# A change to a kernel

A Trainium2 kernel in raw Bass. Each change is traced through the code before it is run; then its result is given, and at the end why.

## The kernel

This version passes the check below. Parts that the changes do not touch are left out, as marked.

~~~python
from contextlib import ExitStack
import numpy as np
import concourse.bass as bass
from concourse import mybir
ALU = mybir.AluOpType
ACT = mybir.ActivationFunctionType
AX = mybir.AxisListType
DVE = mybir.EngineType.DVE
PE = mybir.EngineType.PE
ACT_ENGINE = mybir.EngineType.Activation
F32 = mybir.dt.float32
BF16 = mybir.dt.bfloat16
I32 = mybir.dt.int32
# ... lines 14 to 19 stand in the diff
class Step:
    def __init__(self, k, u, unroll, total):
        self.k, self.u, self.unroll, self.total = k, u, unroll, total
    def back(self, d):
        return Step(self.k, self.u - d, self.unroll, self.total)
    @property
    def n(self):
        return self.k * self.unroll + self.u
    def real(self):
        return not isinstance(self.k, int) or 0 <= self.n < self.total
    def first(self, count):
        return isinstance(self.k, int) and self.n < count
    def slot(self, ring):
        return self.u % ring
    def turn(self, ring):
        return self.k * (self.unroll // ring) + self.u // ring
def run(eng, total, unroll, lag, body):
    head = min(-(-(lag + max(unroll, 4)) // unroll), total // unroll)
    tail = total // unroll
    def turn(k, steps):
        for u in range(steps):
            body(Step(k, u, unroll, total))
    for k in range(head):
        turn(k, unroll)
    if tail > head:
        with eng.Fori(head, tail) as k:
            turn(k, unroll)
    for k in range(tail, -(-(total + lag) // unroll)):
        turn(k, min(unroll, total + lag - k * unroll))
def gnn_kernel(nc, x, src, dst, edge_attr_64, edge_weight, w1, b1, w2, b2, ln_w, ln_b, wq, bq, wk, bk,
               wv, bv, wo, bo, gate, W, a_l, a_r, out):
    N, H = x.shape
    E, RBF = edge_attr_64.shape
    NH0 = 8
    HD0 = H // NH0
    _, NH1, HD1 = a_l.shape
    HE = HD1 + 1
    NT = -(-N // P)
    NLAST = N - (NT - 1) * P
    COLS = 16
    NBLK = -(-E // (P * COLS))
    CC = NBLK * COLS
    REST = E - (NBLK - 1) * P * COLS
    RP, RR = REST // COLS, REST % COLS
    QUADS = CC // 4
    GJ = 2
    GE = GJ * P
    NG = (E + NT * (GE - 1)) // GE
    NG = -(-NG // 4) * 4
    NS = NG * GE
    MINUSED = -(-E // GE)
    REC = H + 4
    KVX = 3 * H
    HR = NH1 * HE
# ... lines 74 to 79 stand in the diff
    row1_dram = nc.dram_tensor("node_row1", [N, ROW1], F32, kind="Internal").ap()
    with ExitStack() as ctx:
        def sb(name, shape, dt=F32):
            return ctx.enter_context(nc.sbuf_tensor(name, shape, dt))
        def sem(name):
            return ctx.enter_context(nc.semaphore(name))
        iota1 = sb("iota1", [P, P])
        iota_g = sb("iota_g", [P, NG])
        row_no = sb("row_no", [P, 1])
        ident = sb("ident", [P, P])
        ident_b = sb("ident_b", [P, P], BF16)
        upper = sb("upper", [P, P])
        ones = sb("ones", [P, P])
# ... lines 93 to 107 left out
        hq = sb("hq", [P, NT, H])
# ... lines 109 to 112 left out
        work = sb("work", [P, NT * CC + NT * CC // 2])
        oh = work[:, NT * CC:].bitcast(BF16).rearrange("p (b c) -> p b c", b=NT)
        rank = work[:, 0:NT * CC].rearrange("p (b c) -> p b c", b=NT)
# ... lines 116 to 123 stand in the diff
        cnt = sb("cnt", [P, NT])
        tot_i = sb("tot_i", [P, NT], I32)
        nch = sb("nch", [P, NT])
        gend = sb("gend", [P, NT])
        off = sb("off", [P, NT])
# ... lines 129 to 135 stand in the diff
        at = [0]
        def carve(n):
            v = arena[:, at[0]:at[0] + n]
            at[0] += n
            assert at[0] <= arena_n, at[0]
            return v
        rbf = carve(2 * COLS * RBF).rearrange("p (s c n) -> p s c n", s=2, c=COLS)
        rbfT = carve(2 * 2 * P).rearrange("p (s c e) -> p s c e", s=2, c=2)
        hidT = carve(2 * 4 * 2 * P).rearrange("p (s m h e) -> p s m h e", s=2, m=2, h=2)
        rows_at = at[0]
# ... lines 146 to 153 left out
        at[0] = rows_at
# ... lines 155 to 158 left out
        at[0] = 0
# ... lines 160 to 163 left out
        prod = carve(GJ * H).rearrange("p (c n) -> p c n", c=GJ)
        msgP = carve(2 * GJ * H).rearrange("p (s c n) -> p s c n", s=2, c=GJ)
        msgA = carve(2 * GJ * H).rearrange("p (s c n) -> p s c n", s=2, c=GJ)
        at[0] = 0
        aT = carve(2 * H).rearrange("p (s c e) -> p s c e", s=2, c=2)
        h2 = carve(2 * H).rearrange("p (s n) -> p s n", s=2)
        isnan = carve(2 * H).bitcast(I32).rearrange("p (s n) -> p s n", s=2)
        zeros = carve(H)
        row1 = carve(4 * HR).rearrange("p (s n) -> p s n", s=4)
        hrp = carve(NT * (ROW1 - HR)).rearrange("p (t n) -> p t n", t=NT)
# ... lines 174 to 183 stand in the diff
        behind = NT * (H + NH1 * HE)
        oneh = work[:, behind:behind + 8 * GJ * P].rearrange("p (s c n) -> p s c n", s=8, c=GJ)
        behind += 8 * GJ * P
        onehT = work[:, behind:behind + 2 * GJ * P].rearrange("p (s c n) -> p s c n", s=2, c=GJ)
        away = sb("away", [P, 2, GJ, P])
        sc = sb("sc", [P, 2, GJ, NH0])
        smax = sb("smax", [P, 2, GJ])
        pe_ = sb("pe_", [P, 2, GJ, NH0])
# ... lines 192 to 209 stand in the diff
                S[name] = sem(name)
            return S[name]
        block = ctx.enter_context(nc.Block())
        def alone(eng):
            eng.sem_inc(s("waited_" + ("pool" if eng is nc.gpsimd else "dve")), 1)
        def tiles_of(eng, k, lag, count=8):
            _, values = nc.values_load_multi_w_load_instructions(
# ... lines 217 to 222 stand in the diff
            r = st.slot(8)
            return kvx_low[:, r, :, :] if r < 4 else kvx_high[:, r - 4, :, :]
        def row_bc(v, n):
            return v.partition_broadcast(P)
        @block.sync
        def _(sp):
# ... lines 229 to 253 left out
            for half in range(2):
                sp.dma_start(w1_sb[half * RBF:(half + 1) * RBF, :], w1[:, :]).then_inc(s("w_in"), 16)
# ... lines 256 to 258 left out
            sp.wait_ge(s("const"), 3)
            sp.dma_start(rec_dram[MINUSED * GE:NS, :].rearrange("(g p j) n -> p g (j n)", p=P, j=GJ),
                         zrows[:, :].unsqueeze(1).to_broadcast([P, NG - MINUSED, GJ * REC])).then_inc(s("zeroed"), 16)
# ... lines 262 to 269 left out
            def store_kvx(st):
# ... lines 271 to 273 left out
                rows = NLAST if isinstance(i, int) and i == NT - 1 else P
# ... lines 275 to 319 left out
        def _(pool):
# ... lines 321 to 344 left out
            def affine(st):
# ... lines 346 to 349 left out
                pool.tensor_tensor(xn, xn, lnw_bc[:, :], ALU.mult).then_inc(s("xn_w"), 1)
                pool.wait_ge(s("xn_w"), i + 1)
                alone(pool)
                pool.tensor_tensor(xn, xn, lnb_bc[:, :], ALU.add).then_inc(s("xn_ready"), 1)
# ... lines 354 to 372 left out
            for r in range(4):
                pool.wait_ge(s(f"scattered{r}"), 16 * 4 * (QUADS // 4))
            def gather0(st):
# ... lines 376 to 379 left out
                alone(pool)
                for j in range(GJ):
                    pool.indirect_dma_start(
                        kvx_g(st)[:, j, :], None, kvx_dram[:, :],
                        bass.IndirectOffsetOnAxis(ap=idxB[:, st.slot(8), j:j + 1], axis=0)).then_inc(
                            s(f"kvx_in{st.slot(8)}"), 16)
            run(pool, NG, 8, 0, gather0)
# ... lines 387 to 394 stand in the diff
                    s("row1_fill"), 1)
            pool.memset(zeros, 0.0).then_inc(s("row1_fill"), 1)
            def products(st):
                i, r = st.n, st.slot(2)
                if not st.first(2):
                    pool.wait_ge(s("hl_ready"), i - 1)
                pool.wait_ge(s("row1_ready"), i + 1)
                alone(pool)
                pool.tensor_tensor(hal[:, r, :].rearrange("p (h d) -> p h d", d=HD1), heads_of(row1, st),
                                   al_bc[:, :].rearrange("p (h d) -> p h d", d=HD1), ALU.mult).then_inc(s("hal"), 1)
            run(pool, NT, 4, 0, lambda st: products(st) if st.real() else None)
            for r in range(4):
# ... lines 407 to 435 stand in the diff
            act.activation(rstd[:, :], rstd[:, :], ACT.Sqrt).then_inc(s("std"), 1)
            act.wait_ge(s("nmr"), 1)
            def relu_h(st):
                i = st.n
                act.activation(hq[:, bass.ds(i, 1), :].rearrange("p a n -> p (a n)"),
                               xs[:, bass.ds(i, 1), :].rearrange("p a n -> p (a n)"), ACT.Relu,
                               bias=nmr[:, bass.ds(i, 1)], scale=rstd[:, bass.ds(i, 1)]).then_inc(s("h_ready"), 1)
            run(act, NT, 5, 0, relu_h)
# ... lines 444 to 446 left out
            def node0(st):
# ... lines 448 to 454 left out
                if st.real():
                    i, r = st.n, st.slot(4)
                    if not st.first(4):
                        act.wait_ge(s(f"kvx_out{r}"), 16 * st.turn(4))
                    act.activation(kvx_st[:, r, 2 * H:3 * H], hq[:, bass.ds(i, 1), :].rearrange("p a n -> p (a n)"),
                                   ACT.Identity, bias=nmr[:, bass.ds(i, 1)], scale=rstd[:, bass.ds(i, 1)]).then_inc(
# ... lines 461 to 463 left out
            def mlp(st):
                if st.real():
                    if not st.first(4):
                        act.wait_ge(s(f"scattered{st.slot(4)}"), 64 * st.turn(4))
                    act.copy(idxA[:, st.slot(4), :], pos_i[:, bass.ds(st.n * 4, 4)]).then_inc(s("idxA_ready"), 1)
                c = st.back(2)
                st = st.back(1)
                if st.real():
# ... lines 472 to 474 left out
                    for m in range(2):
                        bank = 1 + 2 * st.slot(2)
                        act.activation(hidT[:, st.slot(2), m, :, :], ps[:, bank:bank + 2, m * 256:m * 256 + 256],
                                       ACT.Silu, bias=b1_sb[:, m:m + 1]).then_inc(s("hidT"), 1)
                if c.real():
                    act.wait_ge(s("metaA_ready"), c.n + 1)
                    for t in range(2):
                        act.wait_ge(s("recA_ready"), 2 * c.n + t + 1)
                        for i in (2 * t, 2 * t + 1):
                            row = recA[:, c.slot(4), i, :]
                            ins = act.activation(row[:, 0:H], row[:, 0:H], ACT.Copy, scale=row[:, H:H + 1])
                    ins.then_inc(s("rows_cut"), 1)
            run(act, QUADS, 4, 2, mlp)
            def one_hot_away(st, src_ready, away_ready):
                act.wait_ge(src_ready, st.n + 1)
                for j in range(GJ):
                    act.activation(away[:, st.slot(2), j, :], iota1[:, :], ACT.Abs, bias=srcB[:, st.slot(8), j:j + 1],
                                   scale=-1.0).then_inc(away_ready, 1)
            def one_hot_near(st, away_ready, made, used):
                act.wait_ge(away_ready, 2 * st.n + 2)
                if not st.first(8):
                    act.wait_ge(used, st.n - 7)
                act.activation(oneh[:, st.slot(8), :, :], away[:, st.slot(2), :, :], ACT.Relu, bias=1.0,
                               scale=-1.0).then_inc(made, 1)
            def layer0(f):
# ... lines 500 to 510 left out
                if e.real():
# ... lines 512 to 515 left out
                    for j in range(GJ):
                        ins = act.activation(pe_[:, r, j, :], sc[:, r, j, :], ACT.Exp, bias=smax[:, r, j:j + 1],
# ... lines 518 to 523 left out
                if c.real():
# ... lines 525 to 528 left out
                    act.copy(onehT[:, r, :, :], tr[r].rearrange("p (c e) -> p c e", c=GJ)).then_inc(s("onehT0"), 1)
                a = st.back(3)
                if a.real():
                    act.wait_ge(s("qk_sum"), a.n + 1)
                    for j in range(GJ):
                        v = sc[:, a.slot(2), j, :]
                        ins = act.activation(v, v, ACT.Copy, scale=recB[:, a.slot(8), j, H + 3:H + 4])
                    ins.then_inc(s("qk_cut"), 1)
# ... lines 537 to 547 left out
            def node1(st):
                if st.real():
# ... lines 550 to 552 left out
                    act.activation(h2[:, r, :], xs[:, bass.ds(i, 1), :].rearrange("p a n -> p (a n)"), ACT.Relu,
                                   bias=nmr[:, bass.ds(i, 1)], scale=rstd[:, bass.ds(i, 1)]).then_inc(s("h2"), 1)
                b = st.back(1)
                if b.real():
# ... lines 557 to 559 left out
                    act.copy(aT[:, b.slot(2), :, :], tr[b.slot(2)].rearrange(
                        "p (c e) -> p c e", c=2)).then_inc(s("h2T"), 1)
                c = st.back(2)
                if c.real():
                    act.wait_ge(s("w_mm"), c.n + 1)
                    if not c.first(4):
                        act.wait_ge(s(f"row1_out{c.slot(4)}"), 16 * c.turn(4))
                        act.wait_ge(s("hl_ready"), c.n - 3)
                    act.copy(heads_of(row1, c), ps[:, 1 + c.slot(2), 0:H].rearrange("p (h d) -> p h d", d=HD1)).then_inc(
# ... lines 569 to 626 stand in the diff
            def link(ins):
                made[0] += 1
                ins.then_inc(s("chain"), 1)
                dve.wait_ge(s("chain"), made[0])
            dve.wait_ge(s("iota"), 3)
# ... lines 632 to 637 stand in the diff
                dve.wait_ge(s("row_stats"), turn * NT)
                for i in range(NT):
                    ins = dve.bn_aggr(mv[:, i, :], st6[:, i, :])
                link(ins)
            def stats(turn, source, ready):
# ... lines 643 to 646 left out
                run(dve, NT, 5, 0, one)
                aggregate(turn)
            def rstds(n):
                dve.tensor_scalar(rstd[:, :], mv[:, :, 1], EPS, None, ALU.add).then_inc(s("var"), 1)
                dve.wait_ge(s("std"), n)
                link(dve.reciprocal(rstd[:, :], rstd[:, :]))
                dve.scalar_tensor_tensor(nmr[:, :], mv[:, :, 0], -1.0, rstd[:, :], ALU.mult, ALU.mult).then_inc(
# ... lines 654 to 656 left out
            dve.wait_ge(s("const"), 3)
# ... lines 658 to 660 left out
            dve.tensor_scalar(meta_in[:, :, 1], part_i[:, :], 1.0, None, ALU.add).then_inc(s("meta_in"), 1)
            dve.tensor_copy(meta_in[:, :, 2], dst_i[:, :]).then_inc(s("meta_in"), 1)
            dve.tensor_copy(meta_in[:, :, 0], cut_in[:, :]).then_inc(s("meta_in"), 1)
            dve.tensor_scalar(meta_in[:, :, 3], cut_in[:, :], float(HD0) ** -0.5, None, ALU.mult).then_inc(s("meta_in"), 1)
            for b in range(NT):
                ins = dve.tensor_scalar(oh[:, b, :], tile_f[:, :], float(b), None, ALU.is_equal)
# ... lines 667 to 670 left out
            for b in range(NT):
                ins = dve.tensor_tensor_scan(rank[:, b, :], oh[:, b, :], oh[:, b, :], 0.0, ALU.add, ALU.max)
# ... lines 673 to 823 left out
            def node2(st):
                a, b = st, st.back(1)
                if a.real():
                    row, nan = heads_of(row1, a), isnan[:, a.slot(2), :].rearrange("p (h d) -> p h d", d=HD1)
                    dve.wait_ge(s("h2c"), a.n + 1)
                    dve.tensor_tensor(nan, row, row, ALU.not_equal).then_inc(s("isnan"), 1)
                if b.real():
                    r = b.slot(2)
                    dve.wait_ge(s("row1_ready"), b.n + 1)
                    dve.tensor_tensor(har[:, r, :].rearrange("p (h d) -> p h d", d=HD1), heads_of(row1, b),
                                      ar_bc[:, :].rearrange("p (h d) -> p h d", d=HD1), ALU.mult).then_inc(s("har"), 1)
# ... lines 835 to 839 left out
                if b.real():
                    dve.wait_ge(s("har"), b.n + 1)
                    dve.reduce_sum(hrp[:, bass.ds(b.n, 1), 0:NH1].rearrange("p a n -> p (a n)"),
                                   har[:, r, :].rearrange("p (h d) -> p h d", d=HD1), axis=AX.X).then_inc(
                                       s("hr_ready"), 1)
                    dve.wait_ge(s("hal"), b.n + 1)
                    dve.reduce_sum(tile(hl, b.n), hal[:, r, :].rearrange("p (h d) -> p h d", d=HD1),
                                   axis=AX.X).then_inc(s("hl_ready"), 1)
            dve.wait_ge(s("row1_fill"), 5)
            run(dve, NT, 4, 1, node2)
            dve.wait_ge(s("hl_ready"), NT)
            dve.wait_ge(s("acc1_zero"), 3)
            dve.wait_ge(s("hr_ready"), NT)
            parts = hrp[:, :, NH1:ROW1 - HR].bitcast(BF16)
            left = hrp[:, :, 0:NH1]
            for part in range(3):
                piece = parts[:, :, part * NH1:(part + 1) * NH1]
                link(dve.tensor_copy(piece, left))
                if part < 2:
# ... lines 859 to 932 stand in the diff
            link(dve.reciprocal(den[:, :, :], den[:, :, :]))
            def finish(st):
                i = st.n
                for h in range(NH1):
                    cols = slice(h * HD1, (h + 1) * HD1)
                    ins = dve.scalar_tensor_tensor(tile(xs, i)[:, cols], tile(acc1, i)[:, h * HE:h * HE + HD1],
                                                   tile(den, i)[:, h:h + 1], tile(xs, i)[:, cols], ALU.mult, ALU.add)
                ins.then_inc(s("out_ready"), 1)
            run(dve, NT, 5, 0, finish)
        @block.tensor
        def _(pe):
            def transposes(r, a, b, done):
                pe.transpose(tr[r][:, 0:P], a, ident[:, :])
                pe.transpose(tr[r][:, P:2 * P], b, ident[:, :]).then_inc(done, 1)
            pe.wait_ge(s("ident"), 3)
            pe.wait_ge(s("cnt_ready"), 1)
            pe.wait_ge(s("const"), 3)
            pe.matmul(ps[:, 5, 0:NT], ones[:, :], cnt[:, :], start=True, stop=True)
            pe.matmul(ps[:, 5, NT:2 * NT], upper[:, :], cnt[:, :], start=True, stop=True).then_inc(s("cnt_mm"), 1)
            pe.wait_ge(s("w_in"), 16 * 19)
            def node0(st):
# ... lines 954 to 961 left out
                if st.real():
# ... lines 963 to 968 left out
                    for c in range(2):
                        ins = pe.matmul(ps[:, 3 + r, 0:H], xnT[:, r, c, :], wqkv[:, c, 2 * H:3 * H],
# ... lines 971 to 974 left out
            def mlp8(k2, u):
                st = Step(k2, u, 8, QUADS)
                q = st
                if q.real():
                    n, r = q.n, q.slot(2)
                    par, qq = u // 4 % 2, u % 4
                    if qq == 0:
                        last = isinstance(k2, int) and n == QUADS - 4
# ... lines 983 to 1020 left out
            def one_hot_T(st, made, copied, done):
                n, r, r8 = st.n, st.slot(2), st.slot(8)
                pe.wait_ge(made, n + 1)
                if not st.first(2):
                    pe.wait_ge(copied, n - 1)
                transposes(r, oneh[:, r8, 0, :], oneh[:, r8, 1, :], done)
            def layer0(st):
# ... lines 1028 to 1033 left out
                if c.real():
# ... lines 1035 to 1041 left out
                    for j in range(GJ):
                        ins = pe.matmul(ps[:, 3 + r, 0:H], oneh[:, r8, j, :], msgA[:, r, j, :], start=False,
# ... lines 1044 to 1046 left out
                if b.real():
# ... lines 1048 to 1052 left out
                    for j in range(GJ):
                        ins = pe.matmul(ps[:, 1 + r, j * H:(j + 1) * H], onehT[:, r, j, :],
                                        hq[:, bass.ds(t, 1), :].rearrange("p a n -> p (a n)"), start=True, stop=True)
                    ins.then_inc(s("qe_ready"), 1)
            q_tiles = {}
            run(pe, NG, 8, 7, layer0)
            pe.wait_ge(s("acc0_done"), NG)
            def proj(src_of, tr_ready, copied, tr_done, w, mm_done, bank_free):
                def body(st):
# ... lines 1062 to 1070 left out
                    if st.real():
# ... lines 1072 to 1075 left out
                        for c in range(2):
                            ins = pe.matmul(ps[:, 1 + r, 0:H], aT[:, r, c, :], w[:, c, :], start=c == 0,
                                            stop=c == 1)
                        ins.then_inc(mm_done, 1)
# ... lines 1080 to 1084 left out
                return acc0[:, i, 0:P], acc0[:, i, P:2 * P]
            body = proj(transpose_acc, None, s("aT"), s("a_tr"), wo_sb, s("wo_mm"), s("x1"))
            for i in range(NT + 1):
                body(Step(i // 2, i % 2, 2, NT))
# ... lines 1089 to 1143 stand in the diff
    with eng.Fori(1, total // 8 - 1) as k:
        for u in range(8):
            body(k, u)
# ... lines 1147 to 1165 left out
~~~

## The check

Each version is built for the chip and then run in the instruction-level simulator with its race detector on. The run must end, and the outputs must be finite and agree with the reference within bounds. A version can fail by a data race, a semaphore race, a deadlock, NaN or inf, wrong values, a read of memory that it has not written, or a refusal by the build. The simulator fills memory that was never written with NaN and refuses most reads of bytes that still belong to an earlier tile. The race detector takes semaphore waits and drains, with what follows from them, as order. Queue order serves between TensorE's matmuls and transposes, except in the row-tile case below; on another engine it does not order a compute instruction's write after an earlier compute instruction's read, whatever the distance. It also counts as data races, when nothing orders them, two engines on one PSUM bank and 32-partition quadrant, reads included; two matmuls from different row tiles of one tiling mode into one bank and quadrant; and two Pool instructions in which different Q7 cores both read or both write the same 16 partitions, the cores being counted from each operand's start partition. A wait on an engine's compute instruction covers its earlier compute instructions. Most reads of SBUF or PSUM bytes last written under another tensor's name are refused, padding included.

## Change 1, to the kernel above

~~~diff
--- before.py
+++ after.py
@@ -14,6 +14,8 @@
 P = 128
 EPS = 1e-5
 BIG = 2.0 ** 100
+NEW = 2.0 ** 110
+FAR = 2.0 ** 120
 SLOPE = 0.2
 TINY = 1e-16
 AHEAD = 2
@@ -74,6 +76,10 @@
     HP = HR + NH1
     ROW1 = HP + 3 * NH1 // 2
     SKIP = 65536.0
+    BG = 4
+    NB = NG // BG
+    ME = BG + 2
+    PARTS = 3 * NH1
     assert NS < SKIP and N < NT * P and QUADS % 8 == 0 and NT % 5 == 0 and NT % 4 == 1
     rec_dram = nc.dram_tensor("sorted_edges", [NS + NT * GE, REC], F32, kind="Internal").ap()
     kvx_dram = nc.dram_tensor("node_kvx", [N, KVX], F32, kind="Internal").ap()
@@ -116,8 +122,6 @@
         acc0 = work[:, 0:NT * H].rearrange("p (t n) -> p t n", t=NT)
         acc1 = work[:, NT * H:NT * (H + NH1 * HE)].rearrange("p (t n) -> p t n", t=NT)
         hl = sb("hl", [P, NT, NH1])
-        hrmax = sb("hrmax", [P, NT, NH1])
-        mrun = sb("mrun", [P, NT, NH1])
         den = sb("den", [P, NT, NH1])
         tile_f = sb("tile_f", [P, CC])
         pos_i = sb("pos_i", [P, CC], I32)
@@ -129,7 +133,7 @@
         zg_f = sb("zg_f", [P, 3 * NT])
         zg_i = sb("zg_i", [P, NT], I32)
         gt_f = sb("gt_f", [P, NG])
-        gt_i = sb("gt_i", [P, 8 + NG + 8], I32)
+        gt_i = sb("gt_i", [P, 8 + NG + 24], I32)
         meta_s = sb("meta_s", [P, NG, GJ, 2])
         arena_n = 13056
         arena = sb("arena", [P, arena_n])
@@ -174,10 +178,17 @@
         hr_rest = carve(2 * NT * NH1).rearrange("p (s t n) -> p s t n", s=2, t=NT)
         hal = carve(2 * H).rearrange("p (s n) -> p s n", s=2)
         har = carve(2 * H).rearrange("p (s n) -> p s n", s=2)
-        row1_g = carve(8 * GJ * ROW1).rearrange("p (s c n) -> p s c n", s=8, c=GJ)
+        at[0] = 0
+        row1_g = carve(16 * GJ * ROW1).rearrange("p (s c n) -> p s c n", s=16, c=GJ)
         msg1 = carve(2 * GJ * NH1 * HE).rearrange("p (s c n) -> p s c n", s=2, c=GJ)
-        pen = carve(2 * GJ * P // 2).bitcast(BF16).rearrange("p (s n) -> p s n", s=2)
-        onehT4 = carve(4 * GJ * P).rearrange("p (s c n) -> p s c n", s=4, c=GJ)
+        pen = carve(4 * GJ * P // 2).bitcast(BF16).rearrange("p (s n) -> p s n", s=4)
+        hrT = carve(4 * GJ * P // 2).bitcast(BF16).rearrange("p (s n) -> p s n", s=4)
+        fresh = carve(NB * NH1 * ME).rearrange("p (b h e) -> p b h e", b=NB, h=NH1)
+        hq_flat = hq.rearrange("p t n -> p (t n)")
+        oneh1 = hq_flat[:, 0:16 * GJ * P].rearrange("p (s c n) -> p s c n", s=16, c=GJ)
+        onehT8 = hq_flat[:, 16 * GJ * P:24 * GJ * P].rearrange("p (s c n) -> p s c n", s=8, c=GJ)
+        other = hq_flat[:, 24 * GJ * P:24 * GJ * P + NG]
+        assert 24 * GJ * P + NG <= NT * H
         idxA = sb("idxA", [P, 4, 4], I32)
         idxB = sb("idxB", [P, 8, GJ], I32)
         srcB = sb("srcB", [P, 8, GJ])
@@ -192,18 +203,24 @@
         psum_ = sb("psum_", [P, 2, GJ])
         prec = sb("prec", [P, GJ])
         attn = sb("attn", [P, GJ, NH0])
-        gmax = sb("gmax", [P, GJ, NH1])
-        zz = sb("zz", [P, NH1])
-        hm = sb("hm", [P, 4, 2 * NH1])
-        mdiff = sb("mdiff", [P, 8, NH1])
-        mscale = sb("mscale", [P, 8, NH1])
-        ez = sb("ez", [P, GJ, NH1])
-        el = sb("el", [P, GJ, NH1])
-        es = sb("es", [P, GJ, NH1])
-        em = sb("em", [P, 2, GJ, NH1])
-        ew = sb("ew", [P, 2, GJ, NH1])
+        gmx = sb("gmx", [P, 2, NH1, ME])
+        mfw = sb("mfw", [P, NH1, ME])
+        zz = sb("zz", [P, BG + 1, NH1])
+        hmx = sb("hmx", [P, 2, 2, BG + 1, NH1])
+        mdiff = sb("mdiff", [P, 2, NH1])
+        mscale = sb("mscale", [P, 2, NH1])
+        ez = sb("ez", [P, BG * GJ, NH1])
+        el = sb("el", [P, BG * GJ, NH1])
+        es = sb("es", [P, BG * GJ, NH1])
+        em = sb("em", [P, 2, BG * GJ, NH1])
+        ew = sb("ew", [P, 2, BG * GJ, NH1])
+        idxC = sb("idxC", [P, 4, BG, GJ], I32)
+        srcC = sb("srcC", [P, 4, BG, GJ])
+        selcol = sb("selcol", [P, NH1])
+        sel = sb("sel", [P, NH1, P], BF16)
         ps = ctx.enter_context(nc.psum_tensor("ps", [P, 8, 512], F32))
         tr = (ps[:, 0, 0:2 * P], ps[:, 7, 0:2 * P])
+        trh = (ps[0:PARTS, 0, 2 * P:4 * P], ps[0:PARTS, 7, 2 * P:4 * P])
         S = {}
         def s(name):
             if name not in S:
@@ -217,6 +234,17 @@
                 gt_i[0:1, bass.ds(k * 8 + (8 - lag), count)], engines=(eng,), min_val=0, max_val=NT - 1,
                 skip_runtime_bounds_check_because="the table's values are bounded by the minimum with NT - 1")
             return values
+        def tiles16(eng, k, lag, half):
+            _, values = nc.values_load_multi_w_load_instructions(
+                gt_i[0:1, bass.ds(k * 16 + (8 - lag + 8 * half), 8)], engines=(eng,), min_val=0, max_val=NT - 1,
+                skip_runtime_bounds_check_because="the table's values are bounded by the minimum with NT - 1")
+            return values
+        def rows_in(r):
+            return s(f"kvx_in{r}") if r < 8 else s(f"rec_in{r - 8}")
+        def rows_base(r):
+            return (32 if r < 8 else 16) * (NG // 8)
+        def batch(st):
+            return Step(st.k, st.u // BG, 16 // BG, NB)
         def heads_of(rows, st):
             return rows[:, st.slot(4), :].rearrange("p (h d) -> p h d", d=HE)[:, :, 0:HD1]
         def kvx_g(st):
@@ -387,8 +415,8 @@
             pool.wait_ge(s("msgA_ready"), NG)
             pool.wait_ge(s("msgP_ready"), NG)
             pool.memset(acc1[:, :, :], 0.0).then_inc(s("acc1_zero"), 1)
-            pool.memset(hrmax[:, :, :], -BIG).then_inc(s("acc1_zero"), 1)
-            pool.memset(mrun[:, :, :], -BIG).then_inc(s("acc1_zero"), 1)
+            pool.memset(gmx[:, :, :, 0:1], -BIG).then_inc(s("acc1_zero"), 1)
+            pool.memset(gmx[:, :, :, 1:2], -FAR).then_inc(s("acc1_zero"), 1)
             pool.wait_ge(s("acc0_done"), NG)
             for r in range(4):
                 pool.memset(row1[:, r, :].rearrange("p (h d) -> p h d", d=HE)[:, :, HD1:HE], 1.0).then_inc(
@@ -407,29 +435,19 @@
                 pool.wait_ge(s(f"row1_out{r}"), 16 * ((NT - r + 3) // 4))
             pool.wait_ge(s("hr_out"), 32)
             def gather1(st):
-                c = st.back(7)
-                if c.real():
-                    pool.wait_ge(s("exp1"), c.n + 1)
-                    if not c.first(2):
-                        pool.wait_ge(s("agg1_ready"), c.n - 1)
-                    alone(pool)
-                    pool.tensor_tensor(msg1[:, c.slot(2), 1, :].rearrange("p (h d) -> p h d", d=HE),
-                                       row1_g[:, c.slot(8), 1, 0:HR].rearrange("p (h d) -> p h d", d=HE),
-                                       ew[:, c.slot(2), 1, :].unsqueeze(2).to_broadcast([P, NH1, HE]),
-                                       ALU.mult).then_inc(s("msg1b_ready"), 1)
                 if not st.real():
                     return
-                pool.wait_ge(s("idxC_ready"), st.n + 1)
-                if not st.first(8):
-                    pool.wait_ge(s("msg1_ready"), st.n - 7)
-                    pool.wait_ge(s("msg1b_ready"), st.n - 7)
+                if st.u % BG == 0:
+                    pool.wait_ge(s("idxC_ready"), batch(st).n + 1)
+                if not st.first(16):
+                    pool.wait_ge(s("msg1_ready"), st.n - 15)
                 alone(pool)
                 for j in range(GJ):
                     pool.indirect_dma_start(
-                        row1_g[:, st.slot(8), j, :], None, row1_dram[:, :],
-                        bass.IndirectOffsetOnAxis(ap=idxB[:, st.slot(8), j:j + 1], axis=0)).then_inc(
-                            s(f"row1_in{st.slot(8)}"), 16)
-            run(pool, NG, 8, 7, gather1)
+                        row1_g[:, st.slot(16), j, :], None, row1_dram[:, :],
+                        bass.IndirectOffsetOnAxis(ap=idxC[:, batch(st).slot(4), st.u % BG, j:j + 1], axis=0)).then_inc(
+                            rows_in(st.slot(16)), 16)
+            run(pool, NG, 16, 0, gather1)
         @block.scalar
         def _(act):
             act.wait_ge(s("var"), 1)
@@ -569,58 +587,68 @@
                         s("h2c"), 1)
             run(act, NT, 4, 2, node1)
             act.wait_ge(s("meta_s"), NG)
-            act.wait_ge(s("acc1_zero"), 3)
+            act.wait_ge(s("row1_ready"), NT)
+            act.wait_ge(s("hl_ready"), NT)
             act_tiles = {}
+            def indices(f):
+                if not f.first(4):
+                    act.wait_ge(s("hrT_mm"), BG * f.n - 3 * BG)
+                m = meta_s[:, bass.ds(f.n * BG, BG), :, :]
+                act.copy(idxC[:, f.slot(4), :, :], m[:, :, :, 1]).then_inc(s("idxC_ready"), 1)
+                act.copy(srcC[:, f.slot(4), :, :], m[:, :, :, 0]).then_inc(s("srcC_ready"), 1)
+            for i in range(2):
+                indices(Step(0, i, 4, NB))
             def layer1(st):
-                if st.real():
-                    r = st.slot(8)
-                    if not st.first(8):
-                        act.wait_ge(s(f"row1_in{r}"), 32 * st.turn(8))
-                    m = meta_s[:, bass.ds(st.n, 1), :, :].rearrange("p a c n -> p (a c) n")
-                    act.copy(idxB[:, r, :], m[:, :, 1]).then_inc(s("idxC_ready"), 1)
-                    act.copy(srcB[:, r, :], m[:, :, 0]).then_inc(s("srcC_ready"), 1)
-                e = st.back(6)
-                if e.real():
-                    act.wait_ge(s("em"), e.n + 1)
-                    if not e.first(2):
-                        act.wait_ge(s("msg1_ready"), e.n - 1)
-                        act.wait_ge(s("msg1b_ready"), e.n - 1)
-                    r = e.slot(2)
-                    act.activation(ew[:, r, :, :], em[:, r, :, :], ACT.Exp).then_inc(s("exp1"), 1)
-                if st.real():
-                    one_hot_away(st, s("srcC_ready"), s("away1"))
-                if st.u == 0:
-                    act_tiles[8] = tiles_of(ACT_ENGINE, st.k, 8)
-                d = st.back(8)
-                if d.real():
-                    act.wait_ge(s("mscale"), d.n + 1)
-                    if not d.first(1):
-                        act.wait_ge(s("acc1_done"), d.n)
-                    for h in range(NH1):
-                        v = acc1[:, bass.ds(act_tiles[8][st.u], 1), h * HE:(h + 1) * HE].rearrange("p a n -> p (a n)")
-                        ins = act.activation(v, v, ACT.Copy, scale=mscale[:, d.slot(8), h:h + 1])
-                    ins.then_inc(s("acc1_scaled"), 1)
-                if st.real():
-                    one_hot_near(st, s("away1"), s("oneh1"), s("agg1_ready"))
-                e = st.back(6)
-                if e.real():
-                    act.wait_ge(s("mdiff"), e.n + 1)
-                    if not e.first(8):
-                        act.wait_ge(s("acc1_scaled"), e.n - 7)
-                    act.activation(mscale[:, e.slot(8), :], mdiff[:, e.slot(8), :], ACT.Exp).then_inc(
-                        s("mscale"), 1)
+                g, b = st.u % BG, batch(st)
+                if g == 0:
+                    f = b.back(-2)
+                    if f.real():
+                        indices(f)
+                    e = b.back(2)
+                    if e.real():
+                        r = e.slot(2)
+                        act.wait_ge(s("em"), e.n + 1)
+                        if not e.first(2):
+                            act.wait_ge(s("msg1_ready"), BG * e.n - BG)
+                        act.activation(ew[:, r, :, :], em[:, r, :, :], ACT.Exp).then_inc(s("exp1"), 1)
+                        act.wait_ge(s("mdiff"), e.n + 1)
+                        if not e.first(2):
+                            act.wait_ge(s("acc1_scaled"), e.n - 1)
+                        act.activation(mscale[:, r, :], mdiff[:, r, :], ACT.Exp).then_inc(s("mscale"), 1)
+                if st.u % 8 == 0:
+                    act_tiles[0] = tiles16(ACT_ENGINE, st.k, 0, st.u // 8)
+                if st.real():
+                    own = hl[:, bass.ds(act_tiles[0][st.u % 8], 1), :]
+                    if g == 0:
+                        if not b.first(2):
+                            act.wait_ge(s("hm_mm"), b.n - 1)
+                        act.copy(hmx[:, b.slot(2), 0, 0:2, :], own.to_broadcast([P, 2, NH1])).then_inc(s("hl_set"), 1)
+                    else:
+                        act.copy(hmx[:, b.slot(2), 0, 1 + g, :], own.rearrange("p a n -> p (a n)")).then_inc(
+                            s("hl_set"), 1)
+                    act.wait_ge(s("srcC_ready"), b.n + 1)
+                    for j in range(GJ):
+                        act.activation(away[:, st.slot(2), j, :], iota1[:, :], ACT.Abs,
+                                       bias=srcC[:, b.slot(4), g, j:j + 1], scale=-1.0).then_inc(s("away1"), 1)
+                    act.wait_ge(s("away1"), 2 * st.n + 2)
+                    if not st.first(16):
+                        act.wait_ge(s("agg1_ready"), st.n - 15)
+                    act.activation(oneh1[:, st.slot(16), :, :], away[:, st.slot(2), :, :], ACT.Relu, bias=1.0,
+                                   scale=-1.0).then_inc(s("oneh1"), 1)
                 c = st.back(1)
                 if c.real():
                     r = c.slot(2)
                     act.wait_ge(s("oneh_tr1"), c.n + 1)
-                    if not c.first(2):
-                        act.wait_ge(s("hr_mm"), 2 * c.n - 2)
-                    act.activation(pen[:, r, :], tr[r], ACT.Copy, bias=-BIG, scale=BIG).then_inc(s("pen"), 1)
                     if not c.first(4):
-                        act.wait_ge(s("hm_mm"), c.n - 3)
-                    act.copy(onehT4[:, c.slot(4), :, :], tr[r].rearrange("p (c e) -> p c e", c=GJ)).then_inc(
+                        act.wait_ge(s("hr_mm"), c.n - 3)
+                    act.activation(pen[:, c.slot(4), :], tr[r], ACT.Copy, bias=-BIG, scale=BIG).then_inc(s("pen"), 1)
+                    if not c.first(8):
+                        act.wait_ge(s("hm_mm"), batch(c).n - 1)
+                    act.copy(onehT8[:, c.slot(8), :, :], tr[r].rearrange("p (c e) -> p c e", c=GJ)).then_inc(
                         s("onehT1"), 1)
-            run(act, NG, 8, 8, layer1)
+                    act.wait_ge(s("hrT_mm"), c.n + 1)
+                    act.copy(hrT[0:PARTS, c.slot(4), :], trh[r]).then_inc(s("hrT"), 1)
+            run(act, NG, 16, 8, layer1)
         @block.vector
         def _(dve):
             made = [0]
@@ -632,6 +660,11 @@
             dve.tensor_scalar(ident[:, :], iota1[:, :], row_no[:, 0:1], None, ALU.is_equal).then_inc(s("ident"), 1)
             dve.tensor_scalar(ident_b[:, :], iota1[:, :], row_no[:, 0:1], None, ALU.is_equal).then_inc(s("ident"), 1)
             dve.tensor_scalar(upper[:, :], iota1[:, :], row_no[:, 0:1], None, ALU.is_gt).then_inc(s("ident"), 1)
+            dve.wait_ge(s("ident"), 3)
+            link(dve.reduce_sum(selcol[:, :], ident[:, 0:PARTS].rearrange("p (a h) -> p h a", h=NH1), axis=AX.X))
+            dve.wait_ge(s("const"), 1)
+            for h in range(NH1):
+                dve.tensor_scalar(sel[:, h, :], ones[:, :], selcol[:, h:h + 1], None, ALU.mult).then_inc(s("sel"), 1)
             def tile(t, i):
                 return t[:, bass.ds(i, 1), :].rearrange("p a n -> p (a n)")
             def aggregate(turn):
@@ -859,74 +892,101 @@
                     link(dve.tensor_tensor(hr_rest[:, part, :, :], left, piece, ALU.subtract))
                     left = hr_rest[:, part, :, :]
             dve.sem_inc(s("hr_parts"), 1)
+            link(dve.tensor_scalar(gt_f[:, :], gt_f[:, :], float(NT - 1), None, ALU.min))
+            dve.tensor_scalar(other[:, 0:1], gt_f[:, 0:1], 0.0, None, ALU.mult)
+            link(dve.tensor_tensor(other[:, 1:NG], gt_f[:, 1:NG], gt_f[:, 0:NG - 1], ALU.not_equal))
+            changed = other.rearrange("p (b g) -> p b g", g=BG)
+            for h in range(NH1):
+                dve.tensor_scalar(fresh[:, :, h, 0], changed[:, :, 0], 0.0, -FAR, ALU.mult, ALU.add)
+                dve.tensor_scalar(fresh[:, :, h, 1], changed[:, :, 0], -NEW, None, ALU.mult)
+                dve.tensor_scalar(fresh[:, :, h, 2], changed[:, :, 0], 0.0, None, ALU.mult)
+                ins = dve.tensor_scalar(fresh[:, :, h, 3:ME], changed[:, :, 1:BG], -NEW, None, ALU.mult)
+            link(ins)
+            def top(b, last):
+                r = b.slot(2)
+                def step(ins):
+                    ins.then_inc(s("top"), 1)
+                    dve.wait_ge(s("top"), 7 * b.n + count[0])
+                    count[0] += 1
+                count = [1]
+                dve.wait_ge(s("gmax"), last.n + 1)
+                step(dve.tensor_tensor_scan(mfw[:, :, :].rearrange("p h e -> p (h e)"),
+                                            fresh[:, bass.ds(b.n, 1), :, :].rearrange("p b h e -> p (b h e)"),
+                                            gmx[:, r, :, :].rearrange("p h e -> p (h e)"), -BIG, ALU.add, ALU.max))
+                step(dve.tensor_copy(gmx[:, 1 - r, :, 0], mfw[:, :, ME - 1]))
+                for e in range(ME - 2, 1, -1):
+                    step(dve.scalar_tensor_tensor(
+                        mfw[:, :, e], mfw[:, :, e + 1],
+                        fresh[:, bass.ds(b.n, 1), 0, e + 1:e + 2].rearrange("p b e -> p (b e)"),
+                        mfw[:, :, e], ALU.add, ALU.max))
+                dve.wait_ge(s("hl_set"), last.n + 1)
+                if not b.first(2):
+                    dve.wait_ge(s("hm_mm"), b.n - 1)
+                step(dve.tensor_tensor(zz[:, :, :], mfw[:, :, 1:ME].rearrange("p h e -> p e h"), hmx[:, r, 0, :, :],
+                                       ALU.add))
+                step(dve.scalar_tensor_tensor(hmx[:, r, 1, :, :], zz[:, :, :], SLOPE, zz[:, :, :], ALU.mult, ALU.max))
+                dve.sem_inc(s("hm_ready"), 1)
+                if not b.first(2):
+                    dve.wait_ge(s("mscale"), b.n - 1)
+                dve.tensor_tensor(mdiff[:, r, :], hmx[:, r, 1, 0, :], hmx[:, r, 1, 1, :], ALU.subtract).then_inc(
+                    s("mdiff"), 1)
             def layer1(st):
-                a, b, c, d = st.back(3), st.back(5), st.back(6), st.back(8)
-                if a.real():
-                    na = a.n
-                    m_a = hm[:, a.slot(4), NH1:2 * NH1]
-                    dve.wait_ge(s("hr_mm"), 2 * na + 1)
-                    dve.reduce_max(gmax[:, 0, :], ps[:, 1, :].rearrange("p (h e) -> p h e", h=NH1), axis=AX.X).then_inc(
-                        s("gmax"), 1)
-                p = st.back(4)
-                if p.real():
-                    dve.wait_ge(s("mdiff"), p.n + 1)
-                if b.real():
-                    nb, rb = b.n, b.slot(2)
-                    hme = ps[:, 3 + rb, 0:2 * GJ * NH1].rearrange("p (c n) -> p c n", c=GJ)
-                    dve.wait_ge(s("hm_mm"), nb + 1)
-                    dve.tensor_tensor(ez[:, :, :], hme[:, :, 0:NH1], row1_g[:, b.slot(8), :, HR:HP],
-                                      ALU.add).then_inc(s("ez"), 1)
-                if st.u == 0:
-                    tiles[8] = tiles_of(DVE, st.k, 8, 13)
-                ta = tiles[8][st.u + 5]
-                if p.real():
-                    dve.tensor_copy(tile(mrun, tiles[8][st.u + 4]), hm[:, p.slot(4), NH1:2 * NH1])
-                if a.real():
-                    dve.tensor_copy(hm[:, a.slot(4), 0:NH1], tile(hl, ta))
-                    dve.wait_ge(s("gmax"), 2 * na + 1)
-                    dve.tensor_tensor(tile(hrmax, ta), tile(hrmax, ta), gmax[:, 0, :], ALU.max).then_inc(s("hrmax"), 1)
-                if b.real():
-                    dve.wait_ge(s("ez"), nb + 1)
+                g, b = st.u % BG, batch(st)
+                if st.real():
+                    bank = 1 + 2 * st.slot(2)
+                    dve.wait_ge(s("hr_mm"), st.n + 1)
+                    dve.reduce_max(gmx[:, b.slot(2), :, 2 + g],
+                                   ps[:, bank:bank + 2, :].rearrange("p c (h e) -> p (c h) e", h=2),
+                                   axis=AX.X).then_inc(s("gmax"), 1)
+                e = b.back(1)
+                if g == 1 and e.real():
+                    q, r = e.slot(4), e.slot(2)
+                    hme = ps[:, 5 + r, 384:384 + BG * GJ * 2 * NH1].rearrange("p (c n) -> p c n", n=2 * NH1)
+                    rows = row1_g[:, BG * q:BG * q + BG, :, :].rearrange("p s c n -> p (s c) n")
+                    dve.wait_ge(s("hm_mm"), e.n + 1)
+                    dve.tensor_tensor(ez[:, :, :], hme[:, :, 0:NH1], rows[:, :, HR:HP], ALU.add).then_inc(s("ez"), 1)
+                    dve.wait_ge(s("ez"), e.n + 1)
                     dve.scalar_tensor_tensor(el[:, :, :], ez[:, :, :], SLOPE, ez[:, :, :], ALU.mult,
-                                             ALU.max).then_inc(s("el"), 1)
-                if a.real():
-                    dve.wait_ge(s("hr_mm"), 2 * na + 2)
-                    dve.reduce_max(gmax[:, 1, :], ps[:, 2, :].rearrange("p (h e) -> p h e", h=NH1), axis=AX.X).then_inc(
-                        s("gmax"), 1)
-                if b.real():
-                    dve.wait_ge(s("el"), nb + 1)
+                                             ALU.max).then_inc(s("es_steps"), 1)
+                    dve.wait_ge(s("es_steps"), e.n + 1)
                     dve.tensor_tensor(es[:, :, :], el[:, :, :], hme[:, :, NH1:2 * NH1], ALU.subtract).then_inc(
                         s("es"), 1)
-                if a.real():
-                    dve.wait_ge(s("gmax"), 2 * na + 2)
-                    dve.tensor_tensor(tile(hrmax, ta), tile(hrmax, ta), gmax[:, 1, :], ALU.max).then_inc(s("hrmax"), 1)
-                if b.real():
-                    dve.wait_ge(s("es"), nb + 1)
-                    dve.tensor_scalar(em[:, rb, :, :], es[:, :, :], 0.0, None, ALU.min).then_inc(s("em"), 1)
-                if a.real():
-                    dve.wait_ge(s("hrmax"), 2 * na + 2)
-                    dve.tensor_tensor(zz[:, :], tile(hrmax, ta), tile(hl, ta), ALU.add).then_inc(s("zz"), 1)
-                if d.real():
-                    acc = tile(acc1, tiles[8][st.u])
-                    dve.wait_ge(s("agg1_ready"), d.n + 1)
-                    dve.wait_ge(s("acc1_scaled"), d.n + 1)
-                    dve.tensor_tensor(acc, acc, ps[:, 5 + d.slot(2), 0:NH1 * HE], ALU.add).then_inc(
+                    dve.wait_ge(s("es"), e.n + 1)
+                    if not e.first(2):
+                        dve.wait_ge(s("exp1"), e.n - 1)
+                    dve.tensor_scalar(em[:, r, :, :], es[:, :, :], 0.0, None, ALU.min).then_inc(s("em"), 1)
+                m = st.back(6)
+                if m.real():
+                    gm = m.u % BG
+                    if gm == 0:
+                        dve.wait_ge(s("exp1"), batch(m).n + 1)
+                    if not m.first(2):
+                        dve.wait_ge(s("agg1_ready"), m.n - 1)
+                    dve.tensor_tensor(msg1[:, m.slot(2), :, :].rearrange("p c (h d) -> p c h d", d=HE),
+                                      row1_g[:, m.slot(16), :, 0:HR].rearrange("p c (h d) -> p c h d", d=HE),
+                                      ew[:, batch(m).slot(2), GJ * gm:GJ * gm + GJ, :].unsqueeze(3).to_broadcast(
+                                          [P, GJ, NH1, HE]), ALU.mult).then_inc(s("msg1_ready"), 1)
+                if st.u % 8 == 0:
+                    tiles[8] = tiles16(DVE, st.k, 8, st.u // 8)
+                c = st.back(8)
+                if c.real():
+                    acc = tile(acc1, tiles[8][st.u % 8])
+                    if not c.first(1):
+                        dve.wait_ge(s("acc1_done"), c.n)
+                    if c.u % BG == 0:
+                        k = batch(c)
+                        dve.wait_ge(s("mscale"), k.n + 1)
+                        dve.tensor_tensor(acc.rearrange("p (h d) -> p h d", d=HE),
+                                          acc.rearrange("p (h d) -> p h d", d=HE),
+                                          mscale[:, k.slot(2), :].unsqueeze(2).to_broadcast([P, NH1, HE]),
+                                          ALU.mult).then_inc(s("acc1_scaled"), 1)
+                        dve.wait_ge(s("acc1_scaled"), k.n + 1)
+                    dve.wait_ge(s("agg1_ready"), c.n + 1)
+                    dve.tensor_tensor(acc, acc, ps[:, 5 + c.slot(2), 0:NH1 * HE], ALU.add).then_inc(
                         s("acc1_done"), 1)
-                if a.real():
-                    dve.wait_ge(s("zz"), na + 1)
-                    dve.scalar_tensor_tensor(m_a, zz[:, :], SLOPE, zz[:, :], ALU.mult, ALU.max).then_inc(
-                        s("hm_ready"), 1)
-                if c.real():
-                    dve.wait_ge(s("exp1"), c.n + 1)
-                    dve.tensor_tensor(msg1[:, c.slot(2), 0, :].rearrange("p (h d) -> p h d", d=HE),
-                                      row1_g[:, c.slot(8), 0, 0:HR].rearrange("p (h d) -> p h d", d=HE),
-                                      ew[:, c.slot(2), 0, :].unsqueeze(2).to_broadcast([P, NH1, HE]),
-                                      ALU.mult).then_inc(s("msg1_ready"), 1)
-                if a.real():
-                    dve.wait_ge(s("hm_ready"), na + 1)
-                    dve.tensor_tensor(mdiff[:, a.slot(8), :], tile(mrun, ta), m_a, ALU.subtract).then_inc(
-                        s("mdiff"), 1)
-            run(dve, NG, 8, 8, layer1)
+                if g == BG - 1 and st.real():
+                    top(b, st)
+            run(dve, NG, 16, 8, layer1)
             dve.wait_ge(s("acc1_done"), NG)
             accv = acc1.rearrange("p t (h d) -> p t h d", d=HE)
             link(dve.tensor_scalar(den[:, :, :], accv[:, :, :, HD1], TINY, None, ALU.add))
@@ -1089,55 +1149,60 @@
             pe.wait_ge(s("x1"), NT)
             run(pe, NT, 4, 1, proj(h2_of, s("h2"), s("h2T"), s("h2_tr"), W_sb, s("w_mm"), s("h2c")))
             pe.wait_ge(s("h2c"), NT)
-            def spread_hr(b, j):
-                n, r, r8 = b.n, b.slot(2), b.slot(8)
-                if j == 0:
-                    pe.wait_ge(s(f"row1_in{r8}"), 32 * b.turn(8) + 32)
-                    pe.wait_ge(s("pen"), n + 1)
-                if not b.first(1):
-                    pe.wait_ge(s("gmax"), 2 * n + j - 1)
-                bank = ps[:, 1 + j, :]
-                parts = row1_g[:, r8, j, HP:ROW1].bitcast(BF16)
-                for h in range(NH1):
-                    for part in range(3):
-                        i = part * NH1 + h
-                        pe.matmul(bank[:, h * P:(h + 1) * P], parts[:, i:i + 1].to_broadcast([P, P]), ident_b[:, :],
-                                  start=h == 0 and part == 0, stop=False)
-                pe.matmul(bank.rearrange("p (h e) -> p h e", h=NH1), ident_b[:, :],
-                          pen[:, r, j * P:(j + 1) * P].unsqueeze(1).to_broadcast([P, NH1, P]),
-                          start=False, stop=True).then_inc(s("hr_mm"), 1)
+            pe.wait_ge(s("sel"), NH1)
             def layer1(st):
-                a = st.back(1)
-                if a.real():
-                    one_hot_T(a, s("oneh1"), s("onehT1"), s("oneh_tr1"))
+                if st.real():
+                    n, r, r16 = st.n, st.slot(2), st.slot(16)
+                    pe.wait_ge(s("oneh1"), n + 1)
+                    if not st.first(2):
+                        pe.wait_ge(s("onehT1"), n - 1)
+                    transposes(r, oneh1[:, r16, 0, :], oneh1[:, r16, 1, :], s("oneh_tr1"))
+                    pe.wait_ge(rows_in(r16), rows_base(r16) + 32 * st.turn(16) + 32)
+                    if not st.first(2):
+                        pe.wait_ge(s("hrT"), n - 1)
+                    for j in range(GJ):
+                        ins = pe.matmul(trh[r][:, j * P:(j + 1) * P], row1_g[:, r16, j, HP:ROW1].bitcast(BF16),
+                                        ident_b[:, :], start=True, stop=True)
+                    ins.then_inc(s("hrT_mm"), 1)
                 b = st.back(2)
                 if b.real():
-                    spread_hr(b, 0)
-                c = st.back(4)
-                if c.real():
-                    n, r, r4 = c.n, c.slot(2), c.slot(4)
-                    pe.wait_ge(s("onehT1"), n + 1)
-                    pe.wait_ge(s("hm_ready"), n + 1)
-                    if not c.first(2):
-                        pe.wait_ge(s("es"), n - 1)
-                    for j in range(GJ):
-                        ins = pe.matmul(ps[:, 3 + r, j * 8:j * 8 + 8], onehT4[:, r4, j, :],
-                                        hm[:, r4, :], start=True, stop=True)
+                    n, r4, bank = b.n, b.slot(4), 1 + 2 * b.slot(2)
+                    pe.wait_ge(s("pen"), n + 1)
+                    pe.wait_ge(s("hrT"), n + 1)
+                    if not b.first(2):
+                        pe.wait_ge(s("gmax"), n - 1)
+                    for half in range(2):
+                        pe.matmul(ps[:, bank + half, :].rearrange("p (h e) -> p h e", h=2), ident_b[:, :],
+                                  pen[:, r4, :].unsqueeze(1).to_broadcast([P, 2, GJ * P]), start=True, stop=False)
+                        for h in range(2):
+                            ins = pe.matmul(ps[:, bank + half, h * GJ * P:(h + 1) * GJ * P],
+                                            sel[0:PARTS, 2 * half + h, :], hrT[0:PARTS, r4, :],
+                                            start=False, stop=h == 1)
+                    ins.then_inc(s("hr_mm"), 1)
+                e = batch(b).back(1)
+                if b.u % BG == 0 and e.real():
+                    pe.wait_ge(s("onehT1"), BG * e.n + BG)
+                    pe.wait_ge(s("hm_ready"), e.n + 1)
+                    if not e.first(2):
+                        pe.wait_ge(s("es"), e.n - 1)
+                    for g in range(BG):
+                        for j in range(GJ):
+                            at_c = 384 + (g * GJ + j) * 2 * NH1
+                            ins = pe.matmul(ps[:, 5 + e.slot(2), at_c:at_c + 2 * NH1],
+                                            onehT8[:, (BG * e.u + g) % 8, j, :], hmx[:, e.slot(2), :, 1 + g, :],
+                                            start=True, stop=True)
                     ins.then_inc(s("hm_mm"), 1)
-                if b.real():
-                    spread_hr(b, 1)
-                d = st.back(7)
+                d = st.back(9)
                 if d.real():
-                    n, r, r8 = d.n, d.slot(2), d.slot(8)
+                    n, r, r16 = d.n, d.slot(2), d.slot(16)
                     pe.wait_ge(s("msg1_ready"), n + 1)
-                    pe.wait_ge(s("msg1b_ready"), n + 1)
                     if not d.first(2):
                         pe.wait_ge(s("acc1_done"), n - 1)
                     for j in range(GJ):
-                        ins = pe.matmul(ps[:, 5 + r, 0:NH1 * HE], oneh[:, r8, j, :], msg1[:, r, j, :],
+                        ins = pe.matmul(ps[:, 5 + r, 0:NH1 * HE], oneh1[:, r16, j, :], msg1[:, r, j, :],
                                         start=j == 0, stop=j == GJ - 1)
                     ins.then_inc(s("agg1_ready"), 1)
-            run(pe, NG, 8, 8, layer1)
+            run(pe, NG, 16, 9, layer1)
 def run8(eng, total, body):
     for u in range(8):
         body(0, u)
~~~

### Trace

1. Hunks in diff order.
 - Constants `NEW`, `FAR`; `BG = 4`, `NB`, `ME = 6`, `PARTS = 3 * NH1`.
 - `hrmax`, `mrun` removed; `gt_i` gains 16 columns.
 - Arena: `row1_g` has 16 slots at offset 0; `pen`, `hrT`, `fresh` carved; `oneh1`, `onehT8`, `other` lie in `hq`.
 - Small tiles `gmx`, `mfw`, `zz`, `hmx`, `mscale`, `idxC`, `srcC`, `sel`; `trh` in banks 0 and 7.
 - Helpers `tiles16`, `rows_in`, `rows_base`, `batch`.
 - Pool: memsets of `gmx`; a gather 16 deep, with the product moved to DVE.
 - ACT: `indices`, `hmx` own rows, one-hots, `pen`, `onehT8`, `hrT`.
 - DVE: `sel`, `fresh`, `top`, a batched softmax, whole `msg1`, scaling.
 - PE: transposes plus `trh` matmuls, `hr_mm` in banks 1-4, `hm_mm` and the aggregate in banks 5/6.

2. Shapes. The old `bank[:, h*P:(h+1)*P]` over 512 columns gives NH1 = 4, and two transposed halves give H = 256. So HD1 = 64, HE = 65, HR = 260, HP = 264, ROW1 = 270, PARTS = 12. Parts in `HP:ROW1` are 6 fp32, which is 12 bf16, so `trh` has 12 rows as declared. Arena: 16·2·270 = 8640, plus 1040, 512, 512, plus 24·NB. That is 10704 + 24·NB against 13056, and the carve assert guards it.

3. Does `row1_g` at offset 0 overwrite live `row1`, `hrp` or `hr_rest`? Pool waits for all `row1_out{r}` and `hr_out` 32 before the first gather. `hr_out` follows `hr_parts`, which DVE raises after its linked last use of `hrp` and `hr_rest`, and after its `hal`/`har` reductions. Those bytes are free by then.

4. `hq` reuse: ACT writes `oneh1` after `row1_ready` NT and `hl_ready` NT. The layer-0 readers of `hq` are PE matmuls before `acc0_done` NG, which PE waits for before the projections that lead to `row1_ready`. Ordered, and under the same tensor name.

5. `gt_i` tail: `tiles16` at lag 8 or 0 reads up to 8 columns at `k*16 + 8 - lag + 8*half`. The lines that fill `gt_i` are left out, so nothing is concluded about the new columns. `rows_base` assumes that NG is a multiple of 8; the printed rounding is to 4, and the lines that would fix the drawn NG are not shown.

6. DVE `top`: seven `step` calls per batch. Scan 1, copy 1, the loop `range(5 - 1, 1, -1)` gives e = 4, 3, 2, which is 3, then `zz` 1 and the leaky step 1: total 7, matching `7 * b.n + count[0]`. Closed. `gmx[:, 1 - r, :, 0]` carries to the next batch; batch 0 reads slot 0, which Pool set to -BIG, and DVE waited `acc1_zero` 3.

7. PE, first trip, banks 0 and 7. For group n = 0: `transposes(r, ..., s("oneh_tr1"))` writes `tr[0]`, which is `ps[:, 0, 0:256]`, all partitions. PE then waits `rows_in(0)`, skips the `hrT` wait since `st.first(2)`, and issues `pe.matmul(trh[r][:, j * P:(j + 1) * P], ...)` into `ps[0:12, 0, 256:512]`. That is bank 0, quadrant 0.

8. ACT for the same group, at its step 1, `c = st.back(1)`, c.n = 0: `act.wait_ge(s("oneh_tr1"), 1)`, no `hr_mm` wait because `c.first(4)`, then `act.activation(pen[:, 0, :], tr[r], ACT.Copy, ...)` and `act.copy(onehT8[...], tr[r]...)`. Both read bank 0 on all four quadrants. Only after them comes `act.wait_ge(s("hrT_mm"), c.n + 1)`.

9. Is anything ordering those reads against the `trh` write? PE side: before `trh` 0 it waits `oneh1` 1 and the gathered rows. `oneh1` 1 is made in ACT step 0, ahead of `pen` 0. The gathers hang on `idxC_ready`, raised by `indices` before the loop. Neither covers `pen` 0 or `onehT1` 1. ACT side: before `pen` 0 the waits are `oneh_tr1`, `srcC_ready`, `away1`, and none is raised at or after the `trh` matmul. The transposes' increment comes before `trh` in the PE stream, so it does not cover it either.

10. Does a middle trip differ? At n = 20: `trh[0]` waits `onehT1` 19 and `hrT` 19 (groups up to 18) and `rows_in(4)`. `pen` of group 20 waits `oneh_tr1` 21 and `hr_mm` 17. The reads of group 20 are again unordered with the `trh` write of group 20 in the same bank. The columns are disjoint (0:256 and 256:512), but the Trainium skill's PSUM page says two engines collide per bank × quadrant even at disjoint columns, and asks for a guard by bank × quadrant. The pair is therefore a PSUM bank conflict under the check.

11. Banks 5 and 6: suspected sharing of `hme` (384:448) with the aggregate (0:260). `hm_mm` for batch e is in PE step 4e+6, before aggregate 4e-3. DVE reads `hme` in its step 4e+5 after `wait_ge(s("hr_mm"), 4e+6)`, made in PE step 4e+7, so aggregate 4e-3 is covered. A conflict with that one is ruled out.

12. The next aggregate is 4e-2, in PE step 4e+7 after that `hr_mm`. It waits `msg1_ready` 4e-1 and `acc1_done` 4e-3, both met at DVE step 4e+4. For e = 2 it is group 6, bank 5, while DVE's `ez` and `es` read `ps[:, 5 + 0, 384:448]`. No wait joins them: a second conflict. Likewise `hm_mm` of e = 2 (PE step 14, bank 5) follows `hr_mm` 13, which releases DVE step 12, where `acc` of group 4 reads bank 5. Unordered as well.

13. Banks 1-4: `hr_mm` for n waits `gmax` n-1, covering group n-2 in the same pair of banks. Ordered.

14. Other reuse. `ew` slot: ACT waits `msg1_ready` 4e-4, which covers all of batch e-2. `mscale`: waits `acc1_scaled` e-1. `row1_g` slot: `msg1_ready` n-15 covers group n-16, and DVE's `ez` read of that slot comes earlier on DVE. Removal of the Pool product takes `msg1b_ready` with it; no printed line still waits on it.

15. Deadlock probe: DVE step 4e+5 needs PE step 4e+7's `hr_mm`; PE's `hm_mm` needs `hm_ready` from DVE step 4e+3; PE step 4e+7 needs `gmax` 4e+4 from DVE step 4e+3. ACT at step 4e+8 needs `em` from DVE step 4e+5, while DVE 4e+5 needs only ACT steps up to 4e+7. No cycle found.

16. Weighing. The `tr`/`trh` pair in banks 0 and 7 is unordered from the first group on every schedule and occurs before the bank 5 pairs. The forecast is a data race of the PSUM-bank kind: ACT reading `tr[r]` while PE writes `trh[r]`. The unseen `gt_i` fill and the value of NG remain lesser risks.

Verdict before the run: it fails with a data race (chance of passing: 7 in 100).

### Result

The version failed with a data race.

~~~text
PsumBankConflict: PSUM bank conflict (core 0): PE WRITE(ps) and the earlier Activation READ(ps) both use PSUM bank 0, partitions 0-31, and nothing orders them: the earlier instruction is Activation instruction #3474 and engine PE is only synchronized with Activation instructions through #3468.
Prior Instruction I-3068 : ACT TensorCopy out=[dt.float32@hq_set+4096:[[6400, 128], [1, 256]]] in=[dt.float32@ps_set:[[4096, 128], [1, 256]]]  update:S[onehT1]++1
Current Instruction I-10281 :  PE Matmult wait:S[kvx_in0]>=960 out=[dt.float32@ps_set+256:[[4096, 12], [1, 128]]] in=[dt.bfloat16@ident_b_set:[[128, 128], [1, 128]], dt.bfloat16@arena_set+528:[[26112, 128], [1, 12]]] start_tensor_calc=True stop_tensor_calc=True tile_size=(128, 32) tile_position=(0, 0) 
~~~

## Trying a fix

Steps 7 to 10 found it: the `onehT1` copy reads `tr[0]`, bank 0, while PE's `trh` matmul, waiting only `kvx_in0` 960 beyond earlier waits, writes columns 256 on. PE knows Activation through #3468, short of #3474. Step 12's bank 5 pairs are mended too.

~~~diff
--- before.py
+++ after.py
@@ -640,4 +640,5 @@
                     r = c.slot(2)
                     act.wait_ge(s("oneh_tr1"), c.n + 1)
+                    act.wait_ge(s("hrT_mm"), c.n + 1)
                     if not c.first(4):
                         act.wait_ge(s("hr_mm"), c.n - 3)
@@ -647,5 +648,4 @@
                     act.copy(onehT8[:, c.slot(8), :, :], tr[r].rearrange("p (c e) -> p c e", c=GJ)).then_inc(
                         s("onehT1"), 1)
-                    act.wait_ge(s("hrT_mm"), c.n + 1)
                     act.copy(hrT[0:PARTS, c.slot(4), :], trh[r]).then_inc(s("hrT"), 1)
             run(act, NG, 16, 8, layer1)
@@ -945,4 +945,6 @@
                     rows = row1_g[:, BG * q:BG * q + BG, :, :].rearrange("p s c n -> p (s c) n")
                     dve.wait_ge(s("hm_mm"), e.n + 1)
+                    if not e.first(1):
+                        dve.wait_ge(s("agg1_ready"), BG * e.n - 2)
                     dve.tensor_tensor(ez[:, :, :], hme[:, :, 0:NH1], rows[:, :, HR:HP], ALU.add).then_inc(s("ez"), 1)
                     dve.wait_ge(s("ez"), e.n + 1)
@@ -1156,9 +1158,7 @@
                     pe.wait_ge(s("oneh1"), n + 1)
                     if not st.first(2):
-                        pe.wait_ge(s("onehT1"), n - 1)
+                        pe.wait_ge(s("hrT"), n - 1)
                     transposes(r, oneh1[:, r16, 0, :], oneh1[:, r16, 1, :], s("oneh_tr1"))
                     pe.wait_ge(rows_in(r16), rows_base(r16) + 32 * st.turn(16) + 32)
-                    if not st.first(2):
-                        pe.wait_ge(s("hrT"), n - 1)
                     for j in range(GJ):
                         ins = pe.matmul(trh[r][:, j * P:(j + 1) * P], row1_g[:, r16, j, HP:ROW1].bitcast(BF16),
@@ -1184,4 +1184,6 @@
                     pe.wait_ge(s("onehT1"), BG * e.n + BG)
                     pe.wait_ge(s("hm_ready"), e.n + 1)
+                    if not e.first(1):
+                        pe.wait_ge(s("acc1_done"), BG * e.n - 3)
                     if not e.first(2):
                         pe.wait_ge(s("es"), e.n - 1)
@@ -1199,4 +1201,6 @@
                     if not d.first(2):
                         pe.wait_ge(s("acc1_done"), n - 1)
+                    if d.u % BG == 2 and batch(d).back(-1).real():
+                        pe.wait_ge(s("es"), batch(d).n + 2)
                     for j in range(GJ):
                         ins = pe.matmul(ps[:, 5 + r, 0:NH1 * HE], oneh1[:, r16, j, :], msg1[:, r, j, :],
~~~

ACT reads banks 0 and 7 only after `hrT_mm`, and PE rewrites them only after `hrT`. In banks 5 and 6, `acc1_done` guards `hm_mm`, `es` guards group 4e-2, and `agg1_ready` covers the tail, where no `hr_mm` wait remains. Each new wait needs only earlier steps or lines; group NG-2 skips the `es` wait, which could never be met. The left-out `gt_i` fill and the exact NG remain risks. Chance of passing: 77 in 100.

The patched version stopped with an error in the simulator.

~~~text
RuntimeError: Attempt to update semaphore #121 rec_in0 in software dma but it must start at 0 and instead its value is 464
~~~

### A second try, on top of the first

The first patch is neither confirmed nor refuted: the bank message is absent, but this run stopped in gather issue, perhaps before the first `trh` matmul. The new fault is separate. `rows_in` gives slots 8 to 15 of `gather1` the semaphores `rec_in0` to `rec_in7`. Group 8 is the first user, through a software DMA of Pool, and finds 464, that is 16 * 29, in `rec_in0`. Those counts likely come from left-out edge-record loads by a hardware queue. A software DMA's semaphore must start at 0. `kvx_in` is raised by Pool's own `gather0`, and groups 0 to 7 got past it. The upper slots can take unused semaphores with base 0: change 1 freed `row1_in0` to `row1_in7`. The lower base becomes each slot's exact `gather0` count, because `NG // 8` presumes whole eights.

~~~diff
--- before.py
+++ after.py
@@ -241,7 +241,7 @@
             return values
         def rows_in(r):
-            return s(f"kvx_in{r}") if r < 8 else s(f"rec_in{r - 8}")
+            return s(f"kvx_in{r}") if r < 8 else s(f"row1_in{r - 8}")
         def rows_base(r):
-            return (32 if r < 8 else 16) * (NG // 8)
+            return 32 * ((NG - r + 7) // 8) if r < 8 else 0
         def batch(st):
             return Step(st.k, st.u // BG, 16 // BG, NB)
~~~

`row1_in` semaphores start at 0 and only `gather1` raises them, 32 per group, so PE's wait becomes 32 * turn + 32. With NG 232 the lower base stays 928 and the wait 960. The eight names existed before change 1, and several others went, so running out of semaphores is unlikely. The bank guards now face their first full run; `gt_i`'s left-out fill and numerical agreement remain risks. Chance of passing: 77 in 100.

The patched version passed the check.

The patched version passed; it was not run on a chip. The run confirms both cures together: reads in banks 0 and 7 follow `hrT_mm`, and the upper slots count on fresh semaphores. No run tested the banks 5/6 waits alone. For odd e the `es` wait adds unneeded order. "Each new wait needs only earlier steps or lines" is false: DVE step 4e+5 waits for the aggregate of PE step 4e+6. What raises `rec_in` was guessed.

## Why change 1 failed

Two engines on one bank and 32-partition quadrant must be ordered, even at disjoint columns: so say the check and the Trainium skill's PSUM page. In the earlier kernel's layer 1 no other write entered banks 0 and 7 between the transposes and ACT's copies, and `one_hot_T` waited on `copied` before the next transposes. The `hrT` wait moved ahead of the transposes adds no order, since `oneh1` already implied it.

The second fault has its own rule, from the simulator's message: a semaphore must stand at 0 when a software DMA first raises it. `kvx_in`, which Pool's own `gather0` had raised from 0, was accepted at its later value. Before change 1 `gather1` counted on `row1_in`, a set apart from `rec_in`.

A chip could be harmed where the two accesses of the first fault overlap in time: the PSUM page measures a TensorE write against a ScalarE read as `PSUM_COLLISION`, with wrong data. That collision is not run here.

The trace in hindsight. The forecast was right. Steps 8 and 9 decided it: `pen` and `onehT8` wait on `oneh_tr1`, and no wait joins them to the `trh` matmul.

Recounted: 10704 arena columns, seven `top` steps, `hm_mm` in PE step 4e+6 and group 20's waits of 19, 21 and 17 all hold.

Step 12's pairs in bank 5 follow from the code, but no run reported them. The patched version guards them with `acc1_done` and `es`.

Step 11 was false for the last batch: DVE step NG + 1 is past the last group and has no `hr_mm` wait, so nothing put aggregate NG - 7 before the reads of `hme`. The two share bank 6 where `NB` is even. The added `agg1_ready` wait orders them.

Step 1 listed `rows_in`, but no step asked what the reused semaphores held, so the second fault was missed. Step 5 rested on left-out lines: for group 0 the wait of 960 gives NG // 8 = 29, and whether 8 divides NG stays open. Step 3 trusted the unseen raiser of `hr_out`.

To carry over. When a change puts a second matmul output into a PSUM bank that another engine already reads, check that each read is ordered with every PE write to that bank and quadrant, before it or after it, whatever columns each uses. When it reuses a semaphore for a software DMA, check what raised it before.
